# Three-layer compressed interaction network over gathered embeddings, with a dense top

A Trainium2 kernel in raw Bass, and a series of changes to it. Each change is traced through the code, then its result is given.

The kernel runs 128 tiles, each holding 128 batch rows at one of 32 embedding components, through a software pipeline that every engine writes as steps `v` from -4 to 127. The gpsimd queue gathers embeddings into `emb`, spreads batch blocks 1 to 3 into `xx`, and sums products; the vector engine spreads block 0. The tensor engine forms layer 1 from squares of pair sums, and layers 2 and 3 from f16 high and low parts, into a ring of five PSUM banks. The scalar engine multiplies the "A" banks by columns of `xc` into `prods`, while the vector engine accumulates the "D" banks in two chains and merges both. Counting semaphores order all engines and the DMA transposes, and a small dense network on the pooled sums ends the run.

## The inputs

The reference program's inputs, by name, type and shape:

~~~text
dense_ctx: float32 [512, 16]
ids: int32 [512, 48]
tbl_0: float32 [1000, 32]
tbl_1: float32 [12500, 32]
tbl_2: float32 [1000, 32]
tbl_3: float32 [125000, 32]
tbl_4: float32 [1000, 32]
tbl_5: float32 [125000, 32]
tbl_6: float32 [1000, 32]
tbl_7: float32 [12500, 32]
tbl_8: float32 [12500, 32]
tbl_9: float32 [1000, 32]
tbl_10: float32 [1000, 32]
tbl_11: float32 [1000, 32]
tbl_12: float32 [125000, 32]
tbl_13: float32 [125000, 32]
tbl_14: float32 [1000, 32]
tbl_15: float32 [1250, 32]
tbl_16: float32 [125000, 32]
tbl_17: float32 [12500, 32]
tbl_18: float32 [1250, 32]
tbl_19: float32 [125000, 32]
tbl_20: float32 [1000, 32]
tbl_21: float32 [1000, 32]
tbl_22: float32 [1250, 32]
tbl_23: float32 [125000, 32]
tbl_24: float32 [12500, 32]
tbl_25: float32 [1000, 32]
tbl_26: float32 [12500, 32]
tbl_27: float32 [12500, 32]
tbl_28: float32 [1000, 32]
tbl_29: float32 [1000, 32]
tbl_30: float32 [1000, 32]
tbl_31: float32 [1000, 32]
tbl_32: float32 [1250, 32]
tbl_33: float32 [1000, 32]
tbl_34: float32 [1000, 32]
tbl_35: float32 [1000, 32]
tbl_36: float32 [1250, 32]
tbl_37: float32 [1000, 32]
tbl_38: float32 [1250, 32]
tbl_39: float32 [1000, 32]
tbl_40: float32 [1250, 32]
tbl_41: float32 [1250, 32]
tbl_42: float32 [1000, 32]
tbl_43: float32 [1000, 32]
tbl_44: float32 [1000, 32]
tbl_45: float32 [1000, 32]
tbl_46: float32 [1000, 32]
tbl_47: float32 [1000, 32]
W_top1: float32 [448, 512]
b_top1: float32 [512]
W_top2: float32 [512, 256]
b_top2: float32 [256]
W_top3: float32 [256, 1]
L0_rec_W1: float32 [2304, 128]
L0_rec_b1: float32 [128]
L0_rec_W2: float32 [6144, 128]
L0_rec_b2: float32 [128]
L0_rec_W3: float32 [6144, 128]
L0_rec_b3: float32 [128]
~~~

## The kernel

This version passes the check below.

~~~python
from contextlib import ExitStack
import numpy as np
import concourse.bass as bass
import concourse.mybir as mybir
ROWS = [1000, 12500, 1000, 125000, 1000, 125000, 1000, 12500, 12500, 1000, 1000, 1000, 125000, 125000,
        1000, 1250, 125000, 12500, 1250, 125000, 1000, 1000, 1250, 125000, 12500, 1000, 12500, 12500,
        1000, 1000, 1000, 1000, 1250, 1000, 1000, 1000, 1250, 1000, 1250, 1000, 1250, 1250, 1000, 1000,
        1000, 1000, 1000, 1000]
F = len(ROWS)
E = 32
B = 512
P = 128
NB = B // P
TILES = NB * E
CTX = 16
SHIFTS = F // 2 + 1
PAIRS = F * (F + 1) // 2
KT = -(-PAIRS // P)
REST = PAIRS - (KT - 1) * P
COPIES = (0, 32, 64)
STACK = COPIES[-1] + REST
assert REST <= 32
Z = KT * P
Q = 4
BANKS = F // Q
RING = 5
HID1, HID2 = 512, 256
TAKES = ("ADADADADADAD", "DADADADADADD")
A_BANKS = [[n for n in range(BANKS) if t[n] == "A"] for t in TAKES]
D_BANKS = [[n for n in range(BANKS) if t[n] == "D"] for t in TAKES]
NA = [len(a) for a in A_BANKS]
PRODS, FMAS = [Q * len(a) for a in A_BANKS], [Q * len(d) for d in D_BANKS]
CHAINS = 2
SUMS = [n for n in NA]
ADDED = 2
CHUNKS = (1, 0, 2, 3)
PIECES = 4
SPREAD, GROUP, EARLY = 8, 12, 8
W1_SETUP = 8
KF = KT - 1
L1_PASSES = 3 * KF + 1
SETUP = W1_SETUP + 2 * BANKS
PAIR_BANK = (1, 0, 1)
PAIRS_AT = (12, 14, 17)
SCALE, SCALE0 = 2, 4
HALF_RANGE = 2.0 ** -13
SQUARE = 2.0 ** -8
TINY = 1e-30
TINY0 = 1e-20
EXPONENT = 0x7F800000
def build(nc, ids, tables, ctx_in, select, pairs_of, w_pair, w_pair_t, w2, w3, b_cin, wt1, bt1, wt2, bt2, wt3, out):
    f32, f16, i32, u32 = mybir.dt.float32, mybir.dt.float16, mybir.dt.int32, mybir.dt.uint32
    ALU, ACT, AX = mybir.AluOpType, mybir.ActivationFunctionType, mybir.AxisListType
    with ExitStack() as stack:
        def sb(name, shape, dt=f32):
            return stack.enter_context(nc.sbuf_tensor(name, shape, dt))
        def ps(name, shape, dt=f32):
            return stack.enter_context(nc.psum_tensor(name, shape, dt))
        def sem(name):
            return stack.enter_context(nc.semaphore(name))
        def wait(eng, s, value):
            if not (isinstance(value, int) and value <= 0):
                eng.wait_ge(s, value)
        ids_sb = sb("ids_sb", [P, NB, F], i32)
        emb = sb("emb", [P, NB, F, E])
        xx = sb("xx", [P, TILES, F])
        n0, n1 = NA[0] * Q * P, NA[1] * Q * P
        work = sb("work", [P, n0 + n1 + Z])
        prods = [work[:, 0:n0].rearrange("p (a o) -> p a o", a=NA[0]),
                 work[:, n0:n0 + n1].rearrange("p (a o) -> p a o", a=NA[1])]
        zT = work[:, n0 + n1:n0 + n1 + Z].rearrange("p (t c) -> p t c", c=P)
        w1s = sb("w1s", [P, KT, P])
        w1b = sb("w1b", [P, KT, P])
        wsq = sb("wsq", [P, KT, P])
        w1h, w1l = sb("w1h", [P, KT, P], f16), sb("w1l", [P, KF, P], f16)
        zh, zl = sb("zh", [P, KF, P], f16), sb("zl", [P, KF, P], f16)
        wst, zst = w1h[:, KF, :], sb("zst", [P, P], f16)
        sel = sb("sel", [2 * F, Z], f16)
        member = sb("member", [P, KT, F])
        xs0 = sb("xs0", [P, 2, F])
        x0hl = sb("x0hl", [P, 2, P], f16)
        x0T = sb("x0T", [P, P], f16)
        mx0, sc0 = sb("mx0", [P, 2, 2]), sb("sc0", [P, 2])
        mpsq, msq = sb("mpsq", [P, 2]), sb("msq", [P, 2])
        whi = [sb(f"whi{l}", [P, F * P], f16) for l in (2, 3)]
        wlo = [sb(f"wlo{l}", [P, F * P], f16) for l in (2, 3)]
        bcin = sb("bcin", [P, 3, P])
        brow = sb("brow", [1, 3 * P])
        ones = sb("ones", [1, P])
        eye32 = sb("eye32", [P, P])
        eye16 = sb("eye16", [P, P], f16)
        wmax = sb("wmax", [P, 16])
        wmaxr = sb("wmaxr", [1, 6])
        wpow, winv = sb("wpow", [P, 2]), sb("winv", [P, 2])
        zunit = sb("zunit", [P, 1])
        xc = [sb(f"xc{l}", [P, 2, F]) for l in (2, 3)]
        hi = [sb(f"hi{l}", [P, P], f16) for l in (1, 2)]
        lo = [sb(f"lo{l}", [P, P], f16) for l in (1, 2)]
        xT = [sb(f"xT{l}", [P, 2, 2, P], f16) for l in (1, 2)]
        acc = [sb(f"acc{l}", [P, CHAINS * P]) for l in (2, 3)]
        part = [sb(f"part{l}", [P, Q * P]) for l in (2, 3)]
        rest = [sb(f"rest{l}", [P, 2 * P]) for l in (2, 3)]
        psum = [sb(f"psum{l}", [P, P]) for l in (2, 3)]
        msum = [sb(f"msum{l}", [P, P]) for l in (2, 3)]
        tot = [sb(f"tot{l}", [P, 2]) for l in (1, 2)]
        sc = [sb(f"sc{l}", [P, 1]) for l in (1, 2)]
        pooled = sb("pooled", [P, NB + 1, 3, P])
        low = sb("low", [P, NB, F + CTX])
        hT = sb("hT", [P, 4, B])
        wt1_sb = sb("wt1_sb", [P, 4, HID1])
        wt2_sb = sb("wt2_sb", [P, HID1 // P, HID2])
        wt3_sb = sb("wt3_sb", [P, HID2 // P])
        bt1_sb = sb("bt1_sb", [P, HID1 // P])
        bt2_sb = sb("bt2_sb", [P, HID2 // P])
        y_sb = sb("y_sb", [1, B])
        flat = xx[:].rearrange("p t w -> p (t w)")
        h1 = flat[:, 0:4 * B].rearrange("p (c n) -> p c n", n=B)
        h2 = flat[:, 4 * B:6 * B].rearrange("p (c n) -> p c n", n=B)
        raw = [flat, work[:, 0:F * P]]
        ybank = [ps(f"y{n}", [P, Q * P]) for n in range(RING)]
        misc = [ps(f"m{n}", [P, Q * P]) for n in range(2)]
        ends = ps("ends", [P, Q * P])
        chain_end = [[ends[:, (2 * l + c) * P:(2 * l + c + 1) * P] for c in range(CHAINS)] for l in range(2)]
        h1bank = [misc[0], misc[1], ybank[4], ybank[0]]
        h2bank = [ybank[2], ybank[3]]
        turned = [ybank[0], ybank[1], ybank[1], ends]
        outp = [misc[0][:, 0:P], chain_end[0][0], chain_end[1][0]]
        s_ids, s_in, s_top = sem("ids_loaded"), sem("small_loaded"), sem("top_loaded")
        s_sel = sem("select_loaded")
        s_w = [[sem(f"w{l}_{c}_loaded") for c in range(4)] for l in (2, 3)]
        s_first = [sem(f"gathered0_{g}") for g in range(F // GROUP)]
        s_gather = [None] + [sem(f"gathered{b}") for b in range(1, NB)]
        s_const = sem("constants_ready")
        s_wchain, s_wpe, s_split = sem("weight_scale_steps"), sem("weight_scale_pe"), sem("weights_hi")
        s_setup = sem("setup_done")
        s_scaled = sem("weights_scaled_in_psum")
        s_xx = sem("xx_tiles")
        s_x0 = sem("x0_scale_steps")
        s_xs0, s_x0hi, s_x0lo = sem("x0_scaled"), sem("x0_hi"), sem("x0_lo")
        s_msq = sem("layer1_unit")
        s_x0pad = sem("x0_padded")
        s_x0t = sem("x0T_ready")
        s_zt, s_zts = sem("pair_sums_in_psum"), sem("squares_saved")
        s_zst, s_zl = sem("stacked_squares_ready"), sem("squares_lo")
        s_dma = [sem(f"products{l}_added") for l in (2, 3)]
        s_last = sem("last_sums")
        s_mpsq = sem("x0_unit_squared")
        s_l1 = sem("layer1_in_psum")
        s_m = [sem(f"merged{l}") for l in (2, 3)]
        s_pre = [sem(f"pre{l}") for l in (1, 2, 3)]
        s_relu = [sem(f"relu{l}") for l in (1, 2)]
        s_scale = [sem(f"scale{l}_steps") for l in (1, 2)]
        s_hi = [sem(f"hi{l}_ready") for l in (1, 2)]
        s_lo = [sem(f"lo{l}_ready") for l in (1, 2)]
        s_xt = [sem(f"xT{l}_ready") for l in (1, 2)]
        s_y = [sem(f"y{l}_ready") for l in (2, 3)]
        s_prod = [sem(f"products{l}") for l in (2, 3)]
        s_fma = [sem(f"fmas{l}") for l in (2, 3)]
        s_sum = [sem(f"sums{l}") for l in (2, 3)]
        s_pool = [sem(f"pooled{l}") for l in (1, 2, 3)]
        s_xc = [sem(f"xc{l}_ready") for l in (2, 3)]
        s_tt, s_tts, s_low, s_h1p, s_h1, s_h2p, s_h2, s_yp, s_ys, s_out = (
            sem(n) for n in ("hT_in_psum", "hT_saved", "low_ready", "h1_in_psum", "h1_ready", "h2_in_psum",
                             "h2_ready", "y_in_psum", "y_saved", "y_stored"))
        def bank_done(eng, layer, tile, n):
            if n in A_BANKS[layer]:
                wait(eng, s_prod[layer], tile * PRODS[layer] + Q * (A_BANKS[layer].index(n) + 1))
            else:
                wait(eng, s_fma[layer], tile * FMAS[layer] + Q * (D_BANKS[layer].index(n) + 1))
        def steps(eng, step):
            for v in range(-4, 1):
                step(v, v % 2)
            with eng.Fori(0, (TILES - 6) // 2) as pair:
                step(pair * 2 + 1, 1)
                step(pair * 2 + 2, 0)
            for v in range(TILES - 5, TILES):
                step(v, v % 2)
        def active(tile):
            return not isinstance(tile, int) or 0 <= tile < TILES
        block = stack.enter_context(nc.Block())
        @block.sync
        def _(sp):
            sp.dma_start(ids_sb[:], ids.rearrange("(b p) f -> p b f", p=P)).then_inc(s_ids, 16)
            sp.dma_start(w1s[:], w_pair).then_inc(s_in, 16)
            sp.dma_start(w1b[:], w_pair_t).then_inc(s_in, 16)
            sp.dma_start(member[:], pairs_of).then_inc(s_in, 16)
            for l in range(3):
                sp.dma_start(brow[:, l * P:(l + 1) * P], b_cin[l].rearrange("(a n) -> a n", a=1)).then_inc(s_in, 16)
            for l, w in enumerate((w2, w3)):
                for c in range(4):
                    n = F * P // 4
                    sp.dma_start(raw[l][:, c * n:(c + 1) * n], w[:, c * n:(c + 1) * n]).then_inc(s_w[l][c], 16)
            sp.dma_start(sel[:], select).then_inc(s_sel, 16)
            sp.dma_start(low[:, :, F:F + CTX], ctx_in.rearrange("(b p) c -> p b c", p=P)).then_inc(s_top, 16)
            sp.dma_start(wt1_sb[0:F, 0, :], wt1[0:F, :]).then_inc(s_top, 16)
            sp.dma_start(wt1_sb[F:F + CTX, 0, :], wt1[F + 3 * P:F + 3 * P + CTX, :]).then_inc(s_top, 16)
            sp.dma_start(wt1_sb[:, 1:4, :], wt1[F:F + 3 * P, :].rearrange("(c p) n -> p c n", p=P)).then_inc(s_top, 16)
            sp.dma_start(wt2_sb[:], wt2.rearrange("(c p) n -> p c n", p=P)).then_inc(s_top, 16)
            with nc.allow_non_contiguous_dma(reason="a few hundred bias and weight scalars"):
                sp.dma_start(wt3_sb[:], wt3.rearrange("(c p) n -> p (c n)", p=P)).then_inc(s_top, 16)
                sp.dma_start(bt1_sb[:], bt1.rearrange("(c p) -> p c", p=P)).then_inc(s_top, 16)
                sp.dma_start(bt2_sb[:], bt2.rearrange("(c p) -> p c", p=P)).then_inc(s_top, 16)
            def transpose_x0(t, parity):
                wait(sp, s_x0lo, t + 1)
                wait(sp, s_zt, t * 3)
                sp.dma_start(x0T[:], x0hl[:, parity, :], transpose=True).then_inc(s_x0t, 16)
            def transpose_x(l, t, parity):
                wait(sp, s_hi[l], t + 1)
                wait(sp, s_y[l], (t - 1) * BANKS)
                sp.dma_start(xT[l][:, parity, 0, :], hi[l][:], transpose=True).then_inc(s_xt[l], 16)
                wait(sp, s_lo[l], t + 1)
                sp.dma_start(xT[l][:, parity, 1, :], lo[l][:], transpose=True).then_inc(s_xt[l], 16)
            def step(v, parity):
                t0, t1, t3 = v + 3, v + 2, v
                if active(t0):
                    transpose_x0(t0, 1 - parity)
                if active(t3):
                    transpose_x(1, t3, parity)
                if active(t1):
                    transpose_x(0, t1, parity)
            for v in range(-4, TILES):
                step(v, v % 2)
            sp.wait_ge(s_ys, 1)
            sp.dma_start(out.rearrange("n a -> a n"), y_sb[:]).then_inc(s_out, 16)
            sp.wait_ge(s_out, 16)
        @block.gpsimd
        def _(pool):
            def gather(b, fields, landed=None):
                for f in fields:
                    pool.indirect_dma_start(
                        emb[:, b, f, :], None, tables[f],
                        bass.IndirectOffsetOnAxis(ap=ids_sb[:, b, f:f + 1], axis=0)).then_inc(landed or s_gather[b], 16)
            def spread(b, e0, n):
                t0 = b * E + e0
                src = emb[:, b, :, e0:e0 + n].rearrange("p f e -> p e f")
                pool.wait_ge(s_gather[b], 16 * F)
                pool.tensor_scalar(xx[:, t0:t0 + n, :], src, wpow[:, 0:1], None, ALU.mult).then_inc(s_xx, n)
            pool.memset(x0hl[:], 0.0).then_inc(s_x0pad, 1)
            pool.memset(eye32[:], 0.0).then_inc(s_const, 1)
            pool.memset(eye16[:], 0.0).then_inc(s_const, 1)
            pool.memset(ones[:], 1.0).then_inc(s_const, 1)
            pool.wait_ge(s_const, 3)
            for m in (eye32, eye16):
                pool.affine_select(out=m[:], in_=m[:], compare_op=ALU.not_equal, fill=1.0, base=0,
                                   pattern=[[-1, P]], channel_multiplier=1).then_inc(s_const, 1)
            pool.wait_ge(s_ids, 16)
            for f, landed in zip(range(0, F, GROUP), s_first):
                gather(0, range(f, f + GROUP), landed)
            def written(layer, tile, m):
                wait(pool, s_prod[layer], tile * PRODS[layer] + (m + 1) * Q)
            def add_by_dma(layer, tile):
                p = prods[layer]
                written(layer, tile, 2 * ADDED - 1)
                pool.dma_start(p[:, 0:ADDED, :], p[:, ADDED:2 * ADDED, :], accum_op=ALU.add).then_inc(s_dma[layer], 16)
            def sum_rest(layer, tile):
                s, n = s_sum[layer], tile * SUMS[layer]
                a = prods[layer][:, 2 * ADDED, :]
                wait(pool, s, n)
                written(layer, tile, 2 * ADDED)
                for m in range(2 * ADDED + 1, NA[layer]):
                    written(layer, tile, m)
                    pool.tensor_tensor(part[layer][:], a, prods[layer][:, m, :], ALU.add).then_inc(s, 1)
                    a = part[layer][:]
                    n += 1
                    wait(pool, s, n)
                pool.tensor_tensor(rest[layer][:], a[:, 0:2 * P], a[:, 2 * P:4 * P], ALU.add).then_inc(s, 1)
            def sum_all(layer, tile):
                s, n = s_sum[layer], tile * SUMS[layer] + NA[layer] - 2 * ADDED
                p, a = prods[layer], part[layer]
                wait(pool, s_dma[layer], (tile + 1) * 16)
                wait(pool, s, n)
                pool.tensor_tensor(a[:], p[:, 0, :], p[:, 1, :], ALU.add).then_inc(s, 1)
                wait(pool, s, n + 1)
                pool.tensor_tensor(a[:, 0:2 * P], a[:, 0:2 * P], a[:, 2 * P:4 * P], ALU.add).then_inc(s, 1)
                wait(pool, s, n + 2)
                pool.tensor_tensor(a[:, 0:2 * P], a[:, 0:2 * P], rest[layer][:], ALU.add).then_inc(s, 1)
                wait(pool, s, n + 3)
                wait(pool, s_m[layer], tile)
                pool.tensor_tensor(psum[layer][:], a[:, 0:P], a[:, P:2 * P], ALU.add).then_inc(s, 1)
            def sum_last(layer, tile):
                p, a = prods[layer], part[layer]
                written(layer, tile, 1)
                wait(pool, s_sum[layer], tile * SUMS[layer])
                pool.tensor_tensor(a[:], p[:, 0, :], p[:, 1, :], ALU.add).then_inc(s_last, 1)
                for m in range(2, NA[layer]):
                    written(layer, tile, m)
                    wait(pool, s_last, m - 1)
                    pool.tensor_tensor(a[:], a[:], p[:, m, :], ALU.add).then_inc(s_last, 1)
                wait(pool, s_last, NA[layer] - 1)
                pool.tensor_tensor(a[:, 0:2 * P], a[:, 0:2 * P], a[:, 2 * P:4 * P], ALU.add).then_inc(s_last, 1)
                wait(pool, s_last, NA[layer])
                wait(pool, s_m[layer], tile)
                pool.tensor_tensor(psum[layer][:], a[:, 0:P], a[:, P:2 * P], ALU.add).then_inc(s_sum[layer], SUMS[layer])
            def squares_lo(t):
                wait(pool, s_zts, t * 3 + 3)
                pool.tensor_tensor(zl[:], zT[:, 0:KF, :], zh[:], ALU.subtract).then_inc(s_zl, 1)
            def x0_scaled(t):
                wait(pool, s_x0, t * 2 + SCALE0)
                wait(pool, s_x0lo, t)
                pool.tensor_tensor(xs0[:], xx[:, bass.ds(t, 2), :], sc0[:].unsqueeze(2).to_broadcast([P, 2, F]),
                                   ALU.mult).then_inc(s_xs0, 2)
            def x0_lo(t):
                wait(pool, s_x0hi, t + 2)
                pool.tensor_tensor(x0hl[:, :, F:2 * F], xs0[:], x0hl[:, :, 0:F], ALU.subtract).then_inc(s_x0lo, 2)
            rows = [(b, f) for b in range(1, NB) for f in range(F)]
            columns = [(b, e) for b in range(1, NB) for e in range(0, E, SPREAD)]
            given_out = {"rows": 0, "columns": 0}
            def next_gather():
                if given_out["rows"] < len(rows):
                    b, f = rows[given_out["rows"]]
                    gather(b, (f,))
                    given_out["rows"] += 1
            def next_spread(asked):
                i = given_out["columns"]
                if i < len(columns) and asked >= columns[i][0] * F:
                    spread(*columns[i], SPREAD)
                    given_out["columns"] += 1
            def step(v, parity):
                t0, t2, t3 = v + 3, v + 1, v
                asked = given_out["rows"]
                if active(t3 - 1):
                    sum_all(1, t3 - 1)
                if active(t2):
                    add_by_dma(0, t2)
                if parity == 0 and active(v + 4):
                    x0_scaled(v + 4)
                if v > 0 and (parity == 1 or v <= EARLY):
                    next_gather()
                if active(t2):
                    sum_rest(0, t2)
                if parity == 0 and active(v + 4):
                    x0_lo(v + 4)
                if active(t2):
                    sum_all(0, t2)
                if active(t3) and t3 < TILES - 1:
                    add_by_dma(1, t3)
                if active(t0):
                    squares_lo(t0)
                if v > -4:
                    next_gather()
                if -4 < v <= 0:
                    next_gather()
                next_spread(asked)
                if active(t3) and t3 < TILES - 1:
                    sum_rest(1, t3)
            for v in range(-4, TILES):
                step(v, v % 2)
            sum_last(1, TILES - 1)
        @block.tensor
        def _(pe):
            pe.wait_ge(s_const, 5)
            pe.wait_ge(s_in, 6 * 16)
            nc.tensor.matmul(misc[1][:, 0:3 * P], ones[:], brow[:], start=True, stop=True).then_inc(s_wpe, 1)
            pe.wait_ge(s_setup, 1)
            for k in range(KT):
                ins = nc.tensor.matmul(misc[0][0:F, 0:P], member[:, k, :], w1s[:, k, :], start=k == 0, stop=k == KT - 1)
            ins.then_inc(s_wpe, 1)
            pe.wait_ge(s_wchain, 10)
            for g in range(2):
                ins = nc.tensor.transpose(misc[0][0:1, g * P:(g + 1) * P], wmax[:, 8 + g:9 + g], eye32[:])
            ins.then_inc(s_wpe, 1)
            pe.wait_ge(s_wchain, 13)
            nc.tensor.matmul(misc[1][:, 0:2], ones[:], wmaxr[:, 4:6], start=True, stop=True).then_inc(s_wpe, 1)
            pe.wait_ge(s_sel, 16)
            pe.wait_ge(s_setup, SETUP)
            def pair_sums(t, g):
                if g == 0:
                    wait(pe, s_x0t, (t + 1) * 16)
                    wait(pe, s_zst, t)
                elif g == 1:
                    wait(pe, s_pool[0], t + 1)
                else:
                    wait(pe, s_zts, t * 3 + 1)
                for k in range(4 * g, min(4 * g + 4, KT)):
                    ins = nc.tensor.matmul(misc[PAIR_BANK[g]][:, (k % 4) * P:(k % 4 + 1) * P],
                                           sel[:, k * P:(k + 1) * P], x0T[0:2 * F, :], start=True, stop=True)
                ins.then_inc(s_zt, 1)
            l1_passes = [(zh, w1h, k) for k in range(KF)] + [(zh, w1l, k) for k in range(KF)] + \
                [(zst, wst, None)] + [(zl, w1h, k) for k in range(KF)]
            def layer1(t, c):
                if c == 0:
                    wait(pe, s_zts, t * 3 + 3)
                for i in range(L1_PASSES * c // 5, L1_PASSES * (c + 1) // 5):
                    if i == 2 * KF:
                        wait(pe, s_zst, t + 1)
                    if i == 2 * KF + 1:
                        wait(pe, s_zl, t + 1)
                    z, w, k = l1_passes[i]
                    z, w = (z[0:STACK, :], w[0:STACK, :]) if k is None else (z[:, k, :], w[:, k, :])
                    ins = nc.tensor.matmul(misc[0][:, 0:P], z, w, start=i == 0, stop=i == L1_PASSES - 1)
                if c == 4:
                    ins.then_inc(s_l1, 1)
            def y_item(layer, t, m, parity):
                if m == 0:
                    wait(pe, s_xt[layer], (t + 1) * 32)
                dst = ybank[(layer * BANKS + m) % RING]
                cols = slice(m * Q * P, (m + 1) * Q * P)
                for i, (a, w) in enumerate(((0, whi), (0, wlo), (1, whi))):
                    ins = nc.tensor.matmul(dst[:], xT[layer][:, parity, a, :], w[layer][:, cols], start=i == 0, stop=i == 2)
                ins.then_inc(s_y[layer], 1)
            def bank_free(v, n):
                for back, first in ((0, n - RING), (1, 2 * BANKS - 1)):
                    for i in range(first, -1, -1):
                        layer, tile = i // BANKS, v + 1 - i // BANKS - back
                        if i % RING == n % RING and active(tile):
                            return bank_done(pe, layer, tile, i % BANKS)
            last = TILES - 1
            def turn(dst, src, rows):
                for b in range(NB):
                    ins = nc.tensor.transpose(dst[0:rows, b * P:(b + 1) * P], src(b), eye32[:])
                ins.then_inc(s_tt, 1)
            def hidden1(c, ms):
                pe.wait_ge(s_tts, CHUNKS.index(c) + 1)
                k = F + CTX if c == 0 else P
                for m in ms:
                    ins = nc.tensor.matmul(h1bank[m][:], wt1_sb[0:k, c, m * P:(m + 1) * P], hT[0:k, c, :],
                                           start=c == CHUNKS[0], stop=c == CHUNKS[-1])
                    if c == CHUNKS[-1]:
                        ins.then_inc(s_h1p, 1)
            def early_top():
                pe.wait_ge(s_top, 8 * 16)
                pe.wait_ge(s_pool[0], TILES + 1)
                bank_done(pe, 1, last - 1, 9)
                turn(ybank[1], lambda b: pooled[:, b, 0, :], P)
                pe.wait_ge(s_low, NB * PIECES)
                bank_done(pe, 1, last - 1, 8)
                turn(ybank[0], lambda b: low[:, b, :], F + CTX)
                wait(pe, s_zst, TILES)
                hidden1(1, (0, 1))
                hidden1(0, (0, 1))
            def step(v, parity):
                t0, t1, t2, t3 = v + 3, v + 2, v + 1, v
                for n in range(2 * BANKS):
                    if n in PAIRS_AT and active(t0):
                        pair_sums(t0, PAIRS_AT.index(n))
                    if 1 <= n < 6 and active(t1):
                        layer1(t1, n - 1)
                    if n == BANKS and isinstance(v, int) and v == last:
                        early_top()
                    layer, tile = (0, t2) if n < BANKS else (1, t3)
                    if active(tile):
                        bank_free(v, n)
                        y_item(layer, tile, n % BANKS, (1 - parity, parity)[layer])
            steps(pe, step)
            pe.wait_ge(s_pool[1], TILES + 1)
            bank_done(pe, 1, last, 9)
            turn(ybank[1], lambda b: pooled[:, b, 1, :], P)
            bank_done(pe, 1, last, 7)
            bank_done(pe, 1, last, 8)
            hidden1(1, (2, 3))
            hidden1(0, (2, 3))
            hidden1(2, (0, 1))
            pe.wait_ge(s_pool[2], TILES + 1)
            turn(ends, lambda b: pooled[:, b, 2, :], P)
            hidden1(2, (2, 3))
            hidden1(3, (0, 1, 2, 3))
            bank_done(pe, 1, last, 10)
            bank_done(pe, 1, last, 11)
            for c in range(HID1 // P):
                pe.wait_ge(s_h1, c + 1)
                for m in range(HID2 // P):
                    ins = nc.tensor.matmul(h2bank[m][:], wt2_sb[:, c, m * P:(m + 1) * P], h1[:, c, :],
                                           start=c == 0, stop=c == HID1 // P - 1)
                    if c == HID1 // P - 1:
                        ins.then_inc(s_h2p, 1)
            for c in range(HID2 // P):
                pe.wait_ge(s_h2, c + 1)
                ins = nc.tensor.matmul(ybank[1][0:1, :], wt3_sb[:, c:c + 1], h2[:, c, :],
                                       start=c == 0, stop=c == HID2 // P - 1)
            ins.then_inc(s_yp, 1)
        @block.scalar
        def _(act):
            act.wait_ge(s_wchain, 16)
            for l in range(2):
                nc.scalar.activation(whi[l][:], raw[l], ACT.Copy, scale=winv[:, 0:1]).then_inc(s_split, 1)
                for n in range(BANKS):
                    i = l * BANKS + n
                    if i >= RING:
                        act.wait_ge(s_setup, W1_SETUP + i - RING + 1)
                    nc.scalar.activation(ybank[i % RING][:], raw[l][:, n * Q * P:(n + 1) * Q * P], ACT.Copy,
                                         scale=winv[:, 0:1]).then_inc(s_scaled, 1)
            act.wait_ge(s_setup, SETUP)
            act.wait_ge(s_x0pad, 1)
            def products(layer, t, m, parity):
                a = A_BANKS[layer].index(m)
                bank = ybank[(layer * BANKS + m) % RING]
                if a == 0:
                    wait(act, s_xc[layer], t + 1)
                wait(act, s_y[layer], t * BANKS + m + 1)
                wait(act, s_sum[layer], t * SUMS[layer])
                for k in range(Q):
                    j = m * Q + k
                    nc.scalar.activation(prods[layer][:, a, k * P:(k + 1) * P], bank[:, k * P:(k + 1) * P],
                                         ACT.Copy, scale=xc[layer][:, parity, j:j + 1]).then_inc(s_prod[layer], 1)
            def x0_hi(t):
                wait(act, s_xs0, t + 2)
                wait(act, s_x0t, t * 16)
                nc.scalar.activation(x0hl[:, :, 0:F], xs0[:], ACT.Copy).then_inc(s_x0hi, 2)
            def x0_unit(t):
                wait(act, s_x0, t * 2 + 3)
                wait(act, s_pre[0], t)
                nc.scalar.activation(mpsq[:], mx0[:, :, 1], ACT.Square, scale=winv[:, 0:1]).then_inc(s_mpsq, 2)
                wait(act, s_mpsq, t + 2)
                nc.scalar.activation(msq[:], mpsq[:], ACT.Copy, scale=zunit[:]).then_inc(s_msq, 2)
            def square_pairs(t, g):
                wait(act, s_zt, t * 3 + g + 1)
                if g == 0:
                    wait(act, s_l1, t)
                    wait(act, s_zl, t)
                n = min(4, KF - 4 * g)
                if g == 2:
                    rest = misc[PAIR_BANK[g]][0:STACK, n * P:(n + 1) * P]
                    nc.scalar.activation(zst[0:STACK, :], rest, ACT.Square, scale=SQUARE)
                    nc.scalar.activation(misc[PAIR_BANK[g]][0:STACK, (n + 1) * P:(n + 2) * P], rest, ACT.Square,
                                         scale=SQUARE)
                nc.scalar.activation(zh[:, 4 * g:4 * g + n, :].rearrange("p t c -> p (t c)"),
                                     misc[PAIR_BANK[g]][:, 0:n * P], ACT.Square, scale=SQUARE)
                nc.scalar.activation(zT[:, 4 * g:4 * g + n, :].rearrange("p t c -> p (t c)"),
                                     misc[PAIR_BANK[g]][:, 0:n * P], ACT.Square, scale=SQUARE).then_inc(s_zts, 1)
            def relu(l, t):
                wait(act, s_pre[l], t + 1)
                wait(act, s_scale[l], t * SCALE)
                nc.scalar.activation(outp[l], outp[l], ACT.Relu, accum_out=tot[l][:, 0:1]).then_inc(s_relu[l], 1)
            def hi_part(l, t):
                wait(act, s_scale[l], (t + 1) * SCALE)
                wait(act, s_fma[l], (t - 1) * FMAS[l])
                wait(act, s_xt[l], t * 32)
                nc.scalar.activation(hi[l][:], outp[l], ACT.Copy, scale=sc[l][:]).then_inc(s_hi[l], 1)
            def columns(l, t, parity):
                nc.scalar.activation(xc[l][:, parity, :], xx[:, bass.ds(t, 1), :].rearrange("p a f -> p (a f)"),
                                     ACT.Copy, scale=tot[l][:, 1:2]).then_inc(s_xc[l], 1)
            def save_turned(c):
                k = F + CTX if c == 0 else P
                act.wait_ge(s_tt, CHUNKS.index(c) + 1)
                nc.scalar.activation(hT[0:k, c, :], turned[c][0:k, :], ACT.Copy).then_inc(s_tts, 1)
            def step(v, parity):
                t0, t1, t2, t3 = v + 3, v + 2, v + 1, v
                other = 1 - parity
                if isinstance(v, int) and v == TILES - 1:
                    for c in CHUNKS[:2]:
                        save_turned(c)
                for n in range(2 * BANKS):
                    if n in A_BANKS[0] and active(t2):
                        products(0, t2, n, other)
                    if n - BANKS in A_BANKS[1] and active(t3):
                        products(1, t3, n - BANKS, parity)
                    if n == 4 and active(t1):
                        relu(0, t1)
                    if n == 6 and parity == 1 and active(v + 3):
                        x0_unit(v + 3)
                    if n == 10 and parity == 0 and active(v + 4):
                        x0_hi(v + 4)
                    if n == 8 and active(t1):
                        hi_part(0, t1)
                        columns(0, t1, parity)
                    if n in PAIRS_AT and active(t0):
                        square_pairs(t0, PAIRS_AT.index(n))
                    if n == 22 and active(t2):
                        relu(1, t2)
                    if n == 3 and active(t3):
                        hi_part(1, t3)
                        columns(1, t3, parity)
            steps(act, step)
            for c in CHUNKS[2:]:
                save_turned(c)
            act.wait_ge(s_top, 8 * 16)
            for m in range(HID1 // P):
                act.wait_ge(s_h1p, m + 1)
                nc.scalar.activation(h1[:, m, :], h1bank[m][:], ACT.Relu, bias=bt1_sb[:, m:m + 1]).then_inc(s_h1, 1)
            for m in range(HID2 // P):
                act.wait_ge(s_h2p, m + 1)
                nc.scalar.activation(h2[:, m, :], h2bank[m][:], ACT.Relu, bias=bt2_sb[:, m:m + 1]).then_inc(s_h2, 1)
            act.wait_ge(s_yp, 1)
            nc.scalar.activation(y_sb[:], ybank[1][0:1, :], ACT.Copy).then_inc(s_ys, 1)
        @block.vector
        def _(dve):
            for l in range(3):
                nc.vector.memset(pooled[:, :, l, :], 0.0).then_inc(s_pool[l], 1)
            def raw_max(l):
                for c in range(4):
                    dve.wait_ge(s_w[l][c], 16)
                    n = F * P // 4
                    nc.vector.tensor_reduce(wmax[:, 4 * l + c:4 * l + c + 1], raw[l][:, c * n:(c + 1) * n], axis=AX.X,
                                            op=ALU.max, apply_absolute_value=True).then_inc(s_wchain, 1)
            dve.wait_ge(s_in, 6 * 16)
            nc.vector.tensor_tensor(w1s[:], w1s[:], w1b[:], ALU.add).then_inc(s_setup, 1)
            dve.wait_ge(s_setup, 1)
            nc.vector.tensor_scalar(wsq[:], w1s[:], 0.5, None, ALU.mult).then_inc(s_setup, 1)
            dve.wait_ge(s_wpe, 1)
            nc.vector.tensor_copy(bcin[:].rearrange("p l o -> p (l o)"), misc[1][:, 0:3 * P]).then_inc(s_setup, 1)
            raw_max(0)
            dve.wait_ge(s_wpe, 2)
            dve.wait_ge(s_setup, 2)
            nc.vector.scalar_tensor_tensor(wsq[0:F, 0, :], misc[0][0:F, 0:P], -0.5, w1s[0:F, 0, :], ALU.mult,
                                           ALU.add).then_inc(s_setup, 1)
            dve.wait_ge(s_setup, 4)
            nc.vector.tensor_reduce(wmax[:, 9:10], wsq[:].rearrange("p t o -> p (t o)"), axis=AX.X, op=ALU.max,
                                    apply_absolute_value=True).then_inc(s_wchain, 1)
            raw_max(1)
            dve.wait_ge(s_wchain, 9)
            nc.vector.tensor_reduce(wmax[:, 8:9], wmax[:, 0:8], axis=AX.X, op=ALU.max).then_inc(s_wchain, 1)
            dve.wait_ge(s_wpe, 3)
            nc.vector.tensor_reduce(wmaxr[:, 0:2], misc[0][0:1, 0:2 * P].rearrange("p (g n) -> p g n", g=2), axis=AX.X,
                                    op=ALU.max).then_inc(s_wchain, 1)
            dve.wait_ge(s_wchain, 11)
            nc.vector.tensor_scalar(wmaxr[:, 2:4], wmaxr[:, 0:2], TINY, HALF_RANGE, ALU.max, ALU.mult).then_inc(s_wchain, 1)
            dve.wait_ge(s_wchain, 12)
            nc.vector.tensor_scalar(wmaxr[:, 4:6].bitcast(u32), wmaxr[:, 2:4].bitcast(u32), EXPONENT, None,
                                    ALU.bitwise_and).then_inc(s_wchain, 1)
            dve.wait_ge(s_wpe, 4)
            nc.vector.tensor_copy(wpow[:], misc[1][:, 0:2]).then_inc(s_wchain, 1)
            dve.wait_ge(s_wchain, 14)
            nc.vector.reciprocal(winv[:], wpow[:]).then_inc(s_wchain, 1)
            nc.vector.tensor_scalar(zunit[:], wpow[:, 1:2], SQUARE ** -2, None, ALU.mult).then_inc(s_wchain, 1)
            dve.wait_ge(s_wchain, 15)
            nc.vector.tensor_scalar(wsq[:], wsq[:], winv[:, 1:2], None, ALU.mult).then_inc(s_setup, 1)
            dve.wait_ge(s_setup, 5)
            nc.vector.tensor_copy(w1h[:], wsq[:]).then_inc(s_setup, 1)
            dve.wait_ge(s_setup, 6)
            nc.vector.tensor_tensor(w1l[:], wsq[:, 0:KF, :], w1h[:, 0:KF, :], ALU.subtract).then_inc(s_setup, 1)
            rows = slice(COPIES[2], COPIES[2] + REST)
            nc.vector.tensor_tensor(wst[rows, :], wsq[rows, KF, :], wst[rows, :], ALU.subtract).then_inc(s_setup, 1)
            for i in range(2 * BANKS):
                l, n = i // BANKS, i % BANKS
                cols = slice(n * Q * P, (n + 1) * Q * P)
                dve.wait_ge(s_scaled, i + 1)
                nc.vector.tensor_tensor(wlo[l][:, cols], ybank[i % RING][:], whi[l][:, cols],
                                        ALU.subtract).then_inc(s_setup, 1)
            def spread(g, e0, e1):
                fields = slice(g * GROUP, (g + 1) * GROUP)
                return nc.vector.tensor_scalar(xx[:, e0:e1, fields], emb[:, 0, fields, e0:e1].rearrange("p f e -> p e f"),
                                               wpow[:, 0:1], None, ALU.mult)
            for g in range(F // GROUP - 1):
                dve.wait_ge(s_first[g], 16 * GROUP)
                spread(g, 0, E)
            dve.wait_ge(s_first[F // GROUP - 1], 16 * GROUP)
            for e0, e1 in ((0, 4), (4, E)):
                spread(F // GROUP - 1, e0, e1).then_inc(s_xx, e1 - e0)
            def x0_scale(t, i):
                s, done = s_x0, t * 2
                if i == 0:
                    wait(dve, s_xx, t + 2)
                    nc.vector.tensor_reduce(mx0[:, :, 0], xx[:, bass.ds(t, 2), :], axis=AX.X, op=ALU.max,
                                            apply_absolute_value=True).then_inc(s, 2)
                elif i == 1:
                    wait(dve, s, done + 2)
                    wait(dve, s_msq, t)
                    nc.vector.tensor_scalar(mx0[:, :, 1], mx0[:, :, 0], TINY0, HALF_RANGE, ALU.max, ALU.mult).then_inc(s, 1)
                elif i == 2:
                    wait(dve, s, done + 3)
                    wait(dve, s_xs0, t)
                    nc.vector.reciprocal(sc0[:], mx0[:, :, 1]).then_inc(s, 1)
            def stacked_lo(t):
                rows = slice(COPIES[1], COPIES[1] + REST)
                wait(dve, s_zts, t * 3 + 3)
                nc.vector.tensor_tensor(zst[rows, :], misc[PAIR_BANK[2]][rows, 2 * P:3 * P], zst[rows, :],
                                        ALU.subtract).then_inc(s_zst, 1)
            def fma(layer, t, q, parity):
                m, k = D_BANKS[layer][q // Q], q % Q
                j, c = m * Q + k, k % CHAINS
                if q == 0:
                    wait(dve, s_xc[layer], t + 1)
                if k == 0:
                    wait(dve, s_y[layer], t * BANKS + m + 1)
                y = ybank[(layer * BANKS + m) % RING][:, k * P:(k + 1) * P]
                col = xc[layer][:, parity, j:j + 1]
                mine = acc[layer][:, c * P:(c + 1) * P]
                if q == 0:
                    ins = nc.vector.scalar_tensor_tensor(mine, y, col, bcin[:, layer + 1, :], ALU.mult, ALU.add)
                elif q < CHAINS:
                    ins = nc.vector.tensor_scalar(mine, y, col, None, ALU.mult)
                else:
                    wait(dve, s_fma[layer], t * FMAS[layer] + q - CHAINS + 1)
                    dst = chain_end[layer][c] if q >= FMAS[layer] - CHAINS else mine
                    ins = nc.vector.scalar_tensor_tensor(dst, y, col, mine, ALU.mult, ALU.add)
                ins.then_inc(s_fma[layer], 1)
            def merge(layer, t, i):
                if i == 0:
                    wait(dve, s_fma[layer], (t + 1) * FMAS[layer] - 1)
                    wait(dve, s_sum[layer], (t + 1) * SUMS[layer])
                    nc.vector.tensor_tensor(msum[layer][:], chain_end[layer][0], psum[layer][:],
                                            ALU.add).then_inc(s_m[layer], 1)
                else:
                    wait(dve, s_fma[layer], (t + 1) * FMAS[layer])
                    wait(dve, s_m[layer], t + 1)
                    nc.vector.tensor_tensor(outp[layer + 1], chain_end[layer][1], msum[layer][:],
                                            ALU.add).then_inc(s_pre[layer + 1], 1)
            def pre1(t, parity):
                wait(dve, s_l1, t + 1)
                wait(dve, s_msq, t + 1)
                nc.vector.scalar_tensor_tensor(outp[0], outp[0], msq[:, parity:parity + 1], bcin[:, 0, :], ALU.mult,
                                               ALU.add).then_inc(s_pre[0], 1)
            def scale(l, t, i):
                s, done = s_scale[l], t * SCALE
                if i == 0:
                    wait(dve, s_relu[l], t + 1)
                    wait(dve, s_xc[l], t)
                    nc.vector.tensor_scalar(tot[l][:, 1:2], tot[l][:, 0:1], TINY, HALF_RANGE, ALU.max,
                                            ALU.mult).then_inc(s, 1)
                elif i == 1:
                    wait(dve, s, done + 1)
                    wait(dve, s_hi[l], t)
                    nc.vector.reciprocal(sc[l][:], tot[l][:, 1:2]).then_inc(s, 1)
            def lo_part(l, t):
                wait(dve, s_hi[l], t + 1)
                wait(dve, s_xt[l], t * 32)
                nc.vector.scalar_tensor_tensor(lo[l][:], outp[l], sc[l][:], hi[l][:], ALU.mult,
                                               ALU.subtract).then_inc(s_lo[l], 1)
            def over_e(l, t):
                wait(dve, s_pre[l], t + 1)
                wait(dve, s_pool[l], t + 1)
                dst = pooled[:, bass.ds(t >> 5, 1), l, :].rearrange("p a o -> p (a o)")
                nc.vector.scalar_tensor_tensor(dst, outp[l], 0.0, dst, ALU.max, ALU.add).then_inc(s_pool[l], 1)
            def x0_over_e(b, i):
                fields = slice(i * F // PIECES, (i + 1) * F // PIECES)
                nc.vector.tensor_reduce(low[:, b, fields], emb[:, b, fields, :], axis=AX.X, op=ALU.add).then_inc(s_low, 1)
            def step(v, parity):
                t1, t2, t3 = v + 2, v + 1, v
                other = 1 - parity
                for n in range(2 * BANKS):
                    layer, m = n // BANKS, n % BANKS
                    if m not in D_BANKS[layer]:
                        continue
                    for k in range(Q):
                        if active((t2, t3)[layer]):
                            fma(layer, (t2, t3)[layer], D_BANKS[layer].index(m) * Q + k, (other, parity)[layer])
                        if n == 1 and parity == 0 and active(v + 4):
                            x0_scale(v + 4, k)
                        if n == 5 and active(t3):
                            if k == 0:
                                lo_part(1, t3)
                            if k == 1:
                                over_e(1, t3)
                        if n == 3 and k == 3 and active(t1):
                            pre1(t1, parity)
                        if n == 7 and k < SCALE and active(t1):
                            scale(0, t1, k)
                        if n == 9 and k % 2 == 0 and active(t3 - 1):
                            merge(1, t3 - 1, k // 2)
                        if n == 9 and active(t1):
                            if k == 1:
                                lo_part(0, t1)
                            if k == 3:
                                over_e(0, t1)
                        if n == 11 and k == 0 and active(t3 - 1):
                            over_e(2, t3 - 1)
                        if n == 20 and k % 2 == 1 and active(t2):
                            merge(0, t2, k // 2)
                        if n == 22 and k == 0 and active(t1 + 1):
                            stacked_lo(t1 + 1)
                        if n == 23 and k in (1, 3) and active(t2):
                            scale(1, t2, k // 2)
                    if n == 14 and isinstance(v, int) and TILES - 3 - NB * PIECES <= v < TILES - 3:
                        x0_over_e(*divmod(v - TILES + 3 + NB * PIECES, PIECES))
            end = TILES - 4 - NB * PIECES
            for v in range(-4, 1):
                step(v, v % 2)
            with dve.Fori(0, end // 2) as pair:
                step(pair * 2 + 1, 1)
                step(pair * 2 + 2, 0)
            for v in range(end // 2 * 2 + 1, TILES):
                step(v, v % 2)
            for i in range(2):
                merge(1, TILES - 1, i)
            over_e(2, TILES - 1)
def pair_rows():
    pairs = [(i, (i + d) % F) for d in range(SHIFTS) for i in range(F)][:PAIRS]
    first = np.array([i * F + j for i, j in pairs])
    second = np.array([j * F + i for i, j in pairs])
    return first, second
def kernel(**inputs):
    import concourse.bacc as bacc
    from concourse.bass_utils import run_bass_kernel_spmd
    nc = bacc.Bacc("TRN2", target_bir_lowering=False, num_devices=1)
    arrays = {}
    def given(name, a):
        a = np.ascontiguousarray(a)
        arrays[name] = a
        return nc.dram_tensor(name, a.shape, mybir.dt.from_np(a.dtype), kind="ExternalInput").ap()
    first, second = pair_rows()
    w1 = np.asarray(inputs["L0_rec_W1"])
    def copied(a):
        for c in COPIES[1:]:
            a[Z - P + c:Z - P + c + REST] = a[Z - P:Z - P + REST]
        return a
    def by_tile(a):
        return a.reshape(KT, P, -1).transpose(1, 0, 2)
    def weights(rows, off_diagonal):
        w = np.zeros((Z, P), w1.dtype)
        w[off_diagonal:PAIRS] = w1[rows[off_diagonal:]]
        return by_tile(copied(w))
    members = np.zeros((Z, F), np.float32)
    members[np.arange(PAIRS), first // F] = 1
    members[np.arange(PAIRS), first % F] = 1
    distinct = members.copy()
    distinct[:F] = 0
    select = copied(members).T.astype(np.float16)
    ids = given("ids", inputs["ids"])
    tables = [given(f"tbl_{f}", inputs[f"tbl_{f}"]) for f in range(F)]
    args = [
        given("dense_ctx", inputs["dense_ctx"]),
        given("select", np.concatenate([select, select])),
        given("pairs_of", by_tile(distinct)),
        given("w_pair", weights(first, 0)),
        given("w_pair_t", weights(second, F)),
        given("w2", np.asarray(inputs["L0_rec_W2"]).reshape(P, F * P)),
        given("w3", np.asarray(inputs["L0_rec_W3"]).reshape(P, F * P)),
        [given(f"b{l}", inputs[f"L0_rec_b{l}"]) for l in (1, 2, 3)],
        given("W_top1", inputs["W_top1"]), given("b_top1", inputs["b_top1"]),
        given("W_top2", inputs["W_top2"]), given("b_top2", inputs["b_top2"]),
        given("W_top3", inputs["W_top3"]),
    ]
    out = nc.dram_tensor("out", (B, 1), mybir.dt.float32, kind="ExternalOutput").ap()
    build(nc, ids, tables, *args, out)
    result = run_bass_kernel_spmd(nc, [arrays], core_ids=[0])
    return result.results[0]["out"]
~~~

## The check

Each version is built for the chip and then run in the instruction-level simulator with its race detector on. The run must end, and the outputs must be finite and agree with the reference within bounds. A version can fail by a data race (a PSUM bank conflict among them), a semaphore race, a deadlock, NaN or inf, wrong values, a read of memory that it has not written, or a refusal by the build. The simulator fills memory that was never written with NaN and refuses most reads of bytes that still belong to an earlier tile.

## Change 1, to the kernel above

~~~diff
--- before.py
+++ after.py
@@ -31,8 +31,9 @@
 NA = [len(a) for a in A_BANKS]
 PRODS, FMAS = [Q * len(a) for a in A_BANKS], [Q * len(d) for d in D_BANKS]
 CHAINS = 2
-SUMS = [n for n in NA]
 ADDED = 2
+FOLDED = (P, 2 * P)
+SUMS = [n + (w == P) for n, w in zip(NA, FOLDED)]
 CHUNKS = (1, 0, 2, 3)
 PIECES = 4
 SPREAD, GROUP, EARLY = 8, 12, 8
@@ -263,20 +264,30 @@
                     a = part[layer][:]
                     n += 1
                     wait(pool, s, n)
-                pool.tensor_tensor(rest[layer][:], a[:, 0:2 * P], a[:, 2 * P:4 * P], ALU.add).then_inc(s, 1)
+                r = rest[layer]
+                pool.tensor_tensor(r[:], a[:, 0:2 * P], a[:, 2 * P:4 * P], ALU.add).then_inc(s, 1)
+                if FOLDED[layer] == P:
+                    wait(pool, s, n + 1)
+                    pool.tensor_tensor(r[:, 0:P], r[:, 0:P], r[:, P:2 * P], ALU.add).then_inc(s, 1)
             def sum_all(layer, tile):
-                s, n = s_sum[layer], tile * SUMS[layer] + NA[layer] - 2 * ADDED
-                p, a = prods[layer], part[layer]
+                s, n = s_sum[layer], (tile + 1) * SUMS[layer] - 4
+                p, a, w = prods[layer], part[layer], FOLDED[layer]
                 wait(pool, s_dma[layer], (tile + 1) * 16)
                 wait(pool, s, n)
                 pool.tensor_tensor(a[:], p[:, 0, :], p[:, 1, :], ALU.add).then_inc(s, 1)
                 wait(pool, s, n + 1)
                 pool.tensor_tensor(a[:, 0:2 * P], a[:, 0:2 * P], a[:, 2 * P:4 * P], ALU.add).then_inc(s, 1)
                 wait(pool, s, n + 2)
-                pool.tensor_tensor(a[:, 0:2 * P], a[:, 0:2 * P], rest[layer][:], ALU.add).then_inc(s, 1)
+                r = rest[layer][:, 0:w]
+                if w == P:
+                    pool.tensor_tensor(a[:, 0:P], a[:, 0:P], a[:, P:2 * P], ALU.add).then_inc(s, 1)
+                    last = (a[:, 0:P], r)
+                else:
+                    pool.tensor_tensor(a[:, 0:2 * P], a[:, 0:2 * P], r, ALU.add).then_inc(s, 1)
+                    last = (a[:, 0:P], a[:, P:2 * P])
                 wait(pool, s, n + 3)
                 wait(pool, s_m[layer], tile)
-                pool.tensor_tensor(psum[layer][:], a[:, 0:P], a[:, P:2 * P], ALU.add).then_inc(s, 1)
+                pool.tensor_tensor(psum[layer][:], *last, ALU.add).then_inc(s, 1)
             def sum_last(layer, tile):
                 p, a = prods[layer], part[layer]
                 written(layer, tile, 1)
~~~

The change folds the first recurrent layer's `rest` to width `P`, folds `part` before adding it, and derives `SUMS` from the new `FOLDED`. Two things are to be checked: whether the increments of `s_sum` in `sum_rest`, `sum_all` and `sum_last` total `SUMS[layer]` per tile, and whether each in-place add on `rest` and `part` waits for the add that produced its operands.

`NA` is [6, 5], so `SUMS` becomes [7, 5]. For layer 0, `sum_rest` issues one add for m = 5, the `rest` add and the new fold: 3 increments. `sum_all` issues 4, which makes 7. For layer 1, `range(5, 5)` is empty, so 1 + 4 = 5. Tile 127 of layer 1 gets neither function, and `sum_last` adds `SUMS[layer]`, 5, on its final add. `sum_all` starts at `(tile + 1) * SUMS[layer] - 4`, which is 7·tile + 3 and 5·tile + 1, the counts where `sum_rest` stops. The totals match the waits in `products` and `merge`.

The fold of `rest` waits for `n + 1` = 7·tile + 2, the count its producer, the `rest` add, reaches. In `sum_all` the adds into `part` stand behind n, n + 1 and n + 2, and the `psum` add behind n + 3, one count per predecessor. All four quarters of `part` and both halves of `rest` enter `last`. The next tile's `sum_rest` waits for 7·(tile + 1), or 5·(tile + 1) for layer 1, so no add overwrites `part` or `rest` while they are being read.

Verdict: it passes the check.

Result: the version passed the check.

## Change 2, to the kernel above

~~~diff
--- before.py
+++ after.py
@@ -42,11 +42,11 @@
 SETUP = W1_SETUP + 2 * BANKS
 PAIR_BANK = (1, 0, 1)
 PAIRS_AT = (12, 14, 17)
-SCALE, SCALE0 = 2, 4
+SCALE = 4
 HALF_RANGE = 2.0 ** -13
 SQUARE = 2.0 ** -8
 TINY = 1e-30
-TINY0 = 1e-20
+TINY0 = 1e-15
 EXPONENT = 0x7F800000
 def build(nc, ids, tables, ctx_in, select, pairs_of, w_pair, w_pair_t, w2, w3, b_cin, wt1, bt1, wt2, bt2, wt3, out):
     f32, f16, i32, u32 = mybir.dt.float32, mybir.dt.float16, mybir.dt.int32, mybir.dt.uint32
@@ -81,7 +81,7 @@
         x0hl = sb("x0hl", [P, 2, P], f16)
         x0T = sb("x0T", [P, P], f16)
         mx0, sc0 = sb("mx0", [P, 2, 2]), sb("sc0", [P, 2])
-        mpsq, msq = sb("mpsq", [P, 2]), sb("msq", [P, 2])
+        mp0, mpsq, msq = sb("mp0", [P, 2]), sb("mpsq", [P, 2]), sb("msq", [P, 2])
         whi = [sb(f"whi{l}", [P, F * P], f16) for l in (2, 3)]
         wlo = [sb(f"wlo{l}", [P, F * P], f16) for l in (2, 3)]
         bcin = sb("bcin", [P, 3, P])
@@ -295,7 +295,7 @@
                 wait(pool, s_zts, t * 3 + 3)
                 pool.tensor_tensor(zl[:], zT[:, 0:KF, :], zh[:], ALU.subtract).then_inc(s_zl, 1)
             def x0_scaled(t):
-                wait(pool, s_x0, t * 2 + SCALE0)
+                wait(pool, s_x0, t * 2 + SCALE)
                 wait(pool, s_x0lo, t)
                 pool.tensor_tensor(xs0[:], xx[:, bass.ds(t, 2), :], sc0[:].unsqueeze(2).to_broadcast([P, 2, F]),
                                    ALU.mult).then_inc(s_xs0, 2)
@@ -499,7 +499,7 @@
             def x0_unit(t):
                 wait(act, s_x0, t * 2 + 3)
                 wait(act, s_pre[0], t)
-                nc.scalar.activation(mpsq[:], mx0[:, :, 1], ACT.Square, scale=winv[:, 0:1]).then_inc(s_mpsq, 2)
+                nc.scalar.activation(mpsq[:], mp0[:], ACT.Square).then_inc(s_mpsq, 2)
                 wait(act, s_mpsq, t + 2)
                 nc.scalar.activation(msq[:], mpsq[:], ACT.Copy, scale=zunit[:]).then_inc(s_msq, 2)
             def square_pairs(t, g):
@@ -522,7 +522,7 @@
                 wait(act, s_scale[l], t * SCALE)
                 nc.scalar.activation(outp[l], outp[l], ACT.Relu, accum_out=tot[l][:, 0:1]).then_inc(s_relu[l], 1)
             def hi_part(l, t):
-                wait(act, s_scale[l], (t + 1) * SCALE)
+                wait(act, s_scale[l], t * SCALE + 4)
                 wait(act, s_fma[l], (t - 1) * FMAS[l])
                 wait(act, s_xt[l], t * 32)
                 nc.scalar.activation(hi[l][:], outp[l], ACT.Copy, scale=sc[l][:]).then_inc(s_hi[l], 1)
@@ -733,7 +733,7 @@
                                 over_e(1, t3)
                         if n == 3 and k == 3 and active(t1):
                             pre1(t1, parity)
-                        if n == 7 and k < SCALE and active(t1):
+                        if n == 7 and active(t1):
                             scale(0, t1, k)
                         if n == 9 and k % 2 == 0 and active(t3 - 1):
                             merge(1, t3 - 1, k // 2)
@@ -748,8 +748,8 @@
                             merge(0, t2, k // 2)
                         if n == 22 and k == 0 and active(t1 + 1):
                             stacked_lo(t1 + 1)
-                        if n == 23 and k in (1, 3) and active(t2):
-                            scale(1, t2, k // 2)
+                        if n == 23 and active(t2):
+                            scale(1, t2, k)
                     if n == 14 and isinstance(v, int) and TILES - 3 - NB * PIECES <= v < TILES - 3:
                         x0_over_e(*divmod(v - TILES + 3 + NB * PIECES, PIECES))
             end = TILES - 4 - NB * PIECES
~~~

The change sets `SCALE` to 4 in place of `SCALE` and `SCALE0`, raises `TINY0`, calls `scale` for every `k`, and makes `x0_unit` square a new buffer `mp0`. Two things are to be checked: whether `scale` raises `s_scale` by `SCALE` per tile as `relu` and `hi_part` expect, and whether `mp0` is written before `x0_unit` reads it.

The body of `scale` is untouched: it has `if i == 0` and `elif i == 1`, each ending in `.then_inc(s, 1)`. Calls with k of 2 or 3 emit nothing, so `s_scale` rises by 2 per tile. `hi_part(0, 0)` waits for `t * SCALE + 4`, which is 4. The next increment, from `scale(0, 1, 0)`, needs `s_relu[0]` at 2, and `relu(0, 1)` stands behind `hi_part(0, 0)` on the scalar queue. That circle would never open, but it lies at v = -2, n == 8.

`mp0` appears in two lines: its allocation and the read in `x0_unit`. `x0_scale` writes only `mx0` and `sc0`. The scalar engine reaches `x0_unit(0)` at v = -3, n == 6, a step before that circle, and its queue is strict FIFO. The wait `s_x0` ≥ 3 is met by `x0_scale(0, 0)` adding 2 and `x0_scale(0, 1)` adding 1; the `s_pre[0]` wait on 0 is not emitted. The `ACT.Square` therefore reads `mp0` with no write before it. On a chip `msq` would be computed from leftover bytes.

Verdict: it reads memory that it has not written, or goes out of bounds.

Result: the version read memory that it had not written, or went out of bounds.

~~~text
RuntimeError: Attempt to read data for sbuf tensor mp0 (id: 25) accessed memory that's uninitialized
~~~

## Change 3, on top of change 1

~~~diff
--- before.py
+++ after.py
@@ -104,6 +104,8 @@
         psum = [sb(f"psum{l}", [P, P]) for l in (2, 3)]
         msum = [sb(f"msum{l}", [P, P]) for l in (2, 3)]
         tot = [sb(f"tot{l}", [P, 2]) for l in (1, 2)]
+        mp = [sb(f"mp{l}", [P, 1]) for l in (1, 2)]
+        mpw = [sb(f"mpw{l}", [P, 1]) for l in (1, 2)]
         sc = [sb(f"sc{l}", [P, 1]) for l in (1, 2)]
         pooled = sb("pooled", [P, NB + 1, 3, P])
         low = sb("low", [P, NB, F + CTX])
@@ -235,7 +237,7 @@
                 t0 = b * E + e0
                 src = emb[:, b, :, e0:e0 + n].rearrange("p f e -> p e f")
                 pool.wait_ge(s_gather[b], 16 * F)
-                pool.tensor_scalar(xx[:, t0:t0 + n, :], src, wpow[:, 0:1], None, ALU.mult).then_inc(s_xx, n)
+                pool.tensor_copy(xx[:, t0:t0 + n, :], src).then_inc(s_xx, n)
             pool.memset(x0hl[:], 0.0).then_inc(s_x0pad, 1)
             pool.memset(eye32[:], 0.0).then_inc(s_const, 1)
             pool.memset(eye16[:], 0.0).then_inc(s_const, 1)
~~~

The change allocates `mp` and `mpw` and makes the gpsimd `spread` copy `emb` into `xx` instead of multiplying it by `wpow`. Two things are to be checked: whether every tile of `xx` carries the weight factor that `x0_unit` and `columns` assume, and whether `mp` and `mpw` fit in SBUF and are never read unwritten.

The vector `spread` fills tiles 0 to 31 of `xx` with `emb` times `wpow[:, 0:1]`. The gpsimd `spread` fills tiles 32 to 127 and now copies. The consumers are those of the version it starts from: `x0_unit` squares `mx0[:, :, 1]` with `scale=winv[:, 0:1]`, and `columns` multiplies `xx` by `tot[l][:, 1:2]`, against weights that `whi` and `wlo` hold multiplied by `winv`.

`wpow` is 2^-13 times the largest weight, cut to a power of two, so weights below 2 give at most 2^-13. `x0_scaled` divides out each row's own maximum, so from tile 32 on `msq` alone is too large, by `wpow`^-2, at least 2^26. Layers 2 and 3 each gain another 1/`wpow`, reaching at least 2^39 and 2^52.

`mp` and `mpw` are four `[P, 1]` f32 tensors, 16 bytes per partition beside roughly 207,300 of about 208 KiB usable, and no instruction names them. They are harmless. `over_e` adds the swollen tiles into `pooled` for batch rows 128 to 511, and those outputs are wrong.

Verdict: it gives wrong values.

Result: the version gave wrong values.

~~~text
output 0 (512, 1): relative error 3.656e+16 (under 2e-2 is asked for); farthest at (399, 0): -1.014655580951806e+18 for 4.63995361328125
~~~

## Change 4, to the kernel above

~~~diff
--- before.py
+++ after.py
@@ -103,6 +103,8 @@
         psum = [sb(f"psum{l}", [P, P]) for l in (2, 3)]
         msum = [sb(f"msum{l}", [P, P]) for l in (2, 3)]
         tot = [sb(f"tot{l}", [P, 2]) for l in (1, 2)]
+        mp = [sb(f"mp{l}", [P, 1]) for l in (1, 2)]
+        mpw = [sb(f"mpw{l}", [P, 1]) for l in (1, 2)]
         sc = [sb(f"sc{l}", [P, 1]) for l in (1, 2)]
         pooled = sb("pooled", [P, NB + 1, 3, P])
         low = sb("low", [P, NB, F + CTX])
@@ -234,7 +236,7 @@
                 t0 = b * E + e0
                 src = emb[:, b, :, e0:e0 + n].rearrange("p f e -> p e f")
                 pool.wait_ge(s_gather[b], 16 * F)
-                pool.tensor_scalar(xx[:, t0:t0 + n, :], src, wpow[:, 0:1], None, ALU.mult).then_inc(s_xx, n)
+                pool.tensor_copy(xx[:, t0:t0 + n, :], src).then_inc(s_xx, n)
             pool.memset(x0hl[:], 0.0).then_inc(s_x0pad, 1)
             pool.memset(eye32[:], 0.0).then_inc(s_const, 1)
             pool.memset(eye16[:], 0.0).then_inc(s_const, 1)
~~~

The change replaces the gpsimd `spread`'s multiplication by `wpow` with a `tensor_copy` and adds the buffers `mp` and `mpw`. Two things are to be checked: whether the added buffers fit in SBUF with no read of them before a write, and whether `xx` from the gpsimd `spread` has the same scale as `xx` from the vector `spread` and as its consumers require.

`mp` and `mpw` are two `[P, 1]` f32 tensors each, 16 bytes per partition in all. The other shapes add up to roughly 207,300 bytes, under the 208 KiB that the Trainium skill's SBUF page counts as usable. No instruction reads or writes the new tensors, so this place is sound.

`xx` gets its embedding tiles from two writers. The vector `spread` covers block 0, tiles 0 to 31, and multiplies by `wpow[:, 0:1]`. The gpsimd `spread` covers blocks 1 to 3, tiles 32 to 127, and now moves `emb` unscaled. The readers are the same for all tiles. `whi` and `wlo` hold the weights times `winv`, and `columns` relies on `xx` to bring `wpow` back; `x0_unit` likewise squares `mx0` times `winv`. With weights below 2, `wpow` is at most 2^-13. From tile 32 on, layer 1's products are therefore too large by 2^26 or more, layer 2's by 2^39 and layer 3's by 2^52. No semaphore count changes, so the run ends, and `pooled` blocks 1 to 3 give wrong outputs for rows 128 to 511.

Verdict: it gives wrong values.

Result: the version gave wrong values.

~~~text
output 0 (512, 1): relative error 3.656e+16 (under 2e-2 is asked for); farthest at (399, 0): -1.0146554435128525e+18 for 4.63995361328125
~~~
